# A change to a kernel

A Trainium2 kernel in Tile for eight cores. Each change is traced through the code before it is run; then its result is given, and at the end why.

## The inputs

From the reference program:

~~~python
kernel_name = 'mk_conv_preact_d2_conv_nchw384_25aa02'
def setup_float32(seed: int = 0):
    np.random.seed(seed)
    _w = jnp.asarray
    def _rec_inputs():
        import jax
        import jax.numpy as jnp
        _gk = jax.random.key(0)
        x = -0.0001538 + 1 * jax.random.normal(jax.random.fold_in(_gk, 1), (4, 384, 64, 64), jnp.float32)
        return x
    x = _rec_inputs()
    def _L0_conv_setup():
        import jax, jax.numpy as jnp
        import numpy as np
        DIM = 384
        D_STATE = 16
        D_CONV = 4
        EXPAND = 2
        D_INNER = EXPAND * DIM
        DT_RANK = DIM // 16
        B_SZ, H_SP, W_SP = (4, 64, 64)
        def _silu(v):
            return v * jax.nn.sigmoid(v)
        key = jax.random.key(0)
        ks = jax.random.split(key, 12)
        s = lambda k, shape, scale: jax.random.normal(k, shape, dtype=jnp.float32) * scale
        x = jax.random.normal(ks[0], (B_SZ, DIM, H_SP, W_SP), dtype=jnp.float32)
        inputs = {'x': x, 'ln_w': jnp.ones((DIM,), jnp.float32), 'ln_b': jnp.zeros((DIM,), jnp.float32), 'in_proj_w': s(ks[1], (2 * D_INNER, DIM), DIM ** (-0.5)), 'conv_w': s(ks[2], (D_INNER, 1, D_CONV), D_CONV ** (-0.5)), 'conv_b': s(ks[3], (D_INNER,), 0.02), 'x_proj_w': s(ks[4], (DT_RANK + 2 * D_STATE, D_INNER), D_INNER ** (-0.5)), 'dt_w': s(ks[5], (D_INNER, DT_RANK), DT_RANK ** (-0.5)), 'dt_b': s(ks[6], (D_INNER,), 0.5) - 4.0, 'A_log': jnp.log(jnp.broadcast_to(jnp.arange(1, D_STATE + 1, dtype=jnp.float32), (D_INNER, D_STATE))), 'D': jnp.ones((D_INNER,), jnp.float32), 'out_proj_w': s(ks[7], (DIM, D_INNER), D_INNER ** (-0.5))}
        return inputs
    _L0_conv_all = _L0_conv_setup()
    _L0_conv_in = {k: v for k, v in _L0_conv_all.items() if k in ('ln_w', 'ln_b', 'in_proj_w', 'conv_w', 'conv_b', 'x_proj_w', 'dt_w', 'dt_b', 'A_log', 'D', 'out_proj_w', )}
    del _L0_conv_all
    def _L1_conv_setup():
        import jax, jax.numpy as jnp
        import numpy as np
        K, P, S, HEADS = (3, 1, 2, 12)
        key = jax.random.key(0)
        ks = jax.random.split(key, 6)
        B, C, H, W = (8, 384, 64, 64)
        k4h = K ** 4 * HEADS
        return {'x': jax.random.normal(ks[0], (B, C, H, W), jnp.float32), 'attn_w': jax.random.normal(ks[1], (k4h, C), jnp.float32) * 0.02, 'attn_b': jnp.zeros((k4h,), jnp.float32), 'conv_w': jax.random.normal(ks[2], (K * K * C, C), jnp.float32) * np.sqrt(2.0 / (K * K * C)), 'proj_w': jax.random.normal(ks[3], (C, C), jnp.float32) * 0.02, 'proj_b': jnp.zeros((C,), jnp.float32)}
    _L1_conv_all = _L1_conv_setup()
    _L1_conv_in = {k: v for k, v in _L1_conv_all.items() if k in ('attn_w', 'attn_b', 'conv_w', 'proj_w', 'proj_b', )}
    del _L1_conv_all
    return {
        "x": x,
        "L0_conv_ln_w": _L0_conv_in["ln_w"],
        "L0_conv_ln_b": _L0_conv_in["ln_b"],
        "L0_conv_in_proj_w": _L0_conv_in["in_proj_w"],
        "L0_conv_conv_w": _L0_conv_in["conv_w"],
        "L0_conv_conv_b": _L0_conv_in["conv_b"],
        "L0_conv_x_proj_w": _L0_conv_in["x_proj_w"],
        "L0_conv_dt_w": _L0_conv_in["dt_w"],
        "L0_conv_dt_b": _L0_conv_in["dt_b"],
        "L0_conv_A_log": _L0_conv_in["A_log"],
        "L0_conv_D": _L0_conv_in["D"],
        "L0_conv_out_proj_w": _L0_conv_in["out_proj_w"],
        "L1_conv_attn_w": _L1_conv_in["attn_w"],
        "L1_conv_attn_b": _L1_conv_in["attn_b"],
        "L1_conv_conv_w": _L1_conv_in["conv_w"],
        "L1_conv_proj_w": _L1_conv_in["proj_w"],
        "L1_conv_proj_b": _L1_conv_in["proj_b"],
    }
def setup_inputs():
    return {k: jnp.asarray(v).astype(jnp.bfloat16) for k, v in setup_float32(0).items()}
~~~

## The kernel

This version passes the check below. Parts that the changes do not touch are left out, as marked.

~~~python
import numpy as np
import concourse.bass as bass
from concourse import mybir
from concourse.kernels.custom_comms import collective
BF = mybir.dt.bfloat16
F32 = mybir.dt.float32
ALU = mybir.AluOpType
ACT = mybir.ActivationFunctionType
AX = mybir.AxisListType
ET = mybir.EngineType
T = 512
NCH = 8
NS = 16
HEADS = 12
PAIRS = [[0, 1], [2, 3], [4, 5], [6, 7]]
def input_shard_spec():
    return {
        "x": (("core_a", "core_b"), None, None, None),
        "L0_conv_dt_w": ("hbm", None),
        "L0_conv_dt_b": ("hbm",),
        "L0_conv_A_log": ("hbm", None),
        "L0_conv_D": ("hbm",),
        "L0_conv_out_proj_w": (None, "hbm"),
    }
def _bf16(a):
    import ml_dtypes
    return np.asarray(a, dtype=np.float32).astype(ml_dtypes.bfloat16)
def kernel(tc, ins, outs):
# ... lines 29 to 31 left out
    V, S, G, PE = nc.vector, nc.scalar, nc.gpsimd, nc.tensor
    pid = sync.partition_id()
    hb = pid % 2
# ... lines 35 to 45 left out
    P_d = [nc.dram_tensor(f"part{k}", [384, T], BF, kind="Internal") for k in range(NCH)]
    R_d = [nc.dram_tensor(f"red{k}", [384, T], BF, kind="Internal") for k in range(NCH)]
    C_d = [nc.dram_tensor(f"cst{k}", [NS, T], BF, kind="Internal") for k in range(NCH)]
    attnT_d = nc.dram_tensor("attnT_d", [128, 3, 972], BF, kind="Internal")
    convT_d = nc.dram_tensor("convT_d", [9, 128, 3, 384], BF, kind="Internal")
    projT_d = nc.dram_tensor("projT_d", [128, 3, 384], BF, kind="Internal")
    X1_d = nc.dram_tensor("x1pad", [384, 68 * 64], BF, kind="Internal")
    with tc.sbuf_pool(name="keep", bufs=1) as keep:
        ident = keep.tile([128, 128], BF, name="ident")
        sync.dma_start(out=ident[:], in_=ident_d[:, :])
        flags = keep.tile([128, 4], F32, name="flags")
        sync.dma_start(out=flags[:], in_=flag_d[bass.ds(hb, 1), :, :].rearrange("a p f -> p (a f)"))
        ones_col = keep.tile([128, 1], BF, name="ones_col")
        V.memset(ones_col[:], 1.0)
        ones_row = keep.tile([1, 128], BF, name="ones_row")
        V.memset(ones_row[:], 1.0)
        onesm = keep.tile([128, 128], BF, name="onesm")
        V.memset(onesm[:], 1.0)
        epsc = keep.tile([128, 1], F32, name="epsc")
        V.memset(epsc[:], 1e-5)
        st2 = keep.tile([128, 3, NCH, 6], F32, name="st2")
        def gn_coeffs(pool, psum, mv, tag):
            gmask = pool.tile([128, 3, 384], F32, name=f"gmask_{tag}")
            sync.dma_start(out=gmask[:], in_=gmask_d[:, :, :].rearrange("t p c -> p t c"))
            e = pool.tile([128, 3, 2], F32, name=f"e_{tag}")
            sq = pool.tile([128, 3], F32, name=f"sq_{tag}")
            V.tensor_tensor(sq[:], mv[:, :, 0], mv[:, :, 0], ALU.mult)
            V.tensor_copy(e[:, :, 0], mv[:, :, 0])
            V.tensor_tensor(e[:, :, 1], mv[:, :, 1], sq[:], ALU.add)
            gp = psum.tile([128, 512], F32, name="m")
            for ct in range(3):
                for kt in range(3):
                    PE.matmul(gp[:, 2 * ct:2 * ct + 2], gmask[:, kt, 128 * ct:128 * ct + 128], e[:, kt, :],
                              start=(kt == 0), stop=(kt == 2))
            g = pool.tile([128, 3, 2], F32, name=f"g_{tag}")
            V.tensor_scalar(g[:].rearrange("p a b -> p (a b)"), gp[:, 0:6], 1.0 / 12.0, None, ALU.mult)
            var = pool.tile([128, 3], F32, name=f"var_{tag}")
            V.tensor_tensor(sq[:], g[:, :, 0], g[:, :, 0], ALU.mult)
            V.tensor_tensor(var[:], g[:, :, 1], sq[:], ALU.subtract)
            V.tensor_scalar(var[:], var[:], 0.0, None, ALU.max)
            std = pool.tile([128, 3], F32, name=f"std_{tag}")
            S.activation(std[:], var[:], ACT.Sqrt, bias=epsc[:])
            s = pool.tile([128, 3], F32, name=f"s_{tag}")
            V.reciprocal(s[:], std[:])
            b = pool.tile([128, 3], F32, name=f"b_{tag}")
            V.tensor_tensor(b[:], g[:, :, 0], s[:], ALU.mult)
            V.tensor_scalar(b[:], b[:], -1.0, None, ALU.mult)
            return s, b
        with tc.sbuf_pool(name="mw", bufs=1) as mw:
            inT = mw.tile([128, 3, 1152], BF, name="inT")
            wb = mw.tile([128, 9], F32, name="wb")
            xpT = mw.tile([128, 6, 56], BF, name="xpT")
            dtT = mw.tile([24, 384], BF, name="dtT")
            outT = mw.tile([128, 3, 384], BF, name="outT")
            cdiag = mw.tile([128, 6, 4, 128], BF, name="cdiag")
            convb = mw.tile([128, 6], F32, name="convb")
            dtb = mw.tile([128, 3], F32, name="dtb")
            aneg = mw.tile([128, 3, NS], F32, name="aneg")
            ddiag = mw.tile([128, 3, 128], BF, name="ddiag")
            fident = mw.tile([128, 128], BF, name="fident")
            sb1 = mw.tile([128, 6], F32, name="sb1")
            rstd = mw.tile([128, 32], BF, name="rstd")
            maskI = mw.tile([128, 128, 4], BF, name="maskI")
            V.tensor_copy(maskI[:], ident[:].unsqueeze(2).to_broadcast([128, 128, 4]))
            V.tensor_scalar(fident[:], ident[:], flags[:, 0:1], None, ALU.mult)
            with tc.sbuf_pool(name="pw", bufs=1) as pw, tc.psum_pool(name="pps", bufs=4) as pps:
                lnw = pw.tile([128, 3], BF, name="lnw")
                sync.dma_start(out=lnw[:], in_=ins["L0_conv_ln_w"].rearrange("(t p) -> p t", p=128))
                lnb = pw.tile([128, 3], BF, name="lnb")
                sync.dma_start(out=lnb[:], in_=ins["L0_conv_ln_b"].rearrange("(t p) -> p t", p=128))
                lnw32 = pw.tile([128, 3], F32, name="lnw32")
                V.tensor_copy(lnw32[:], lnw[:])
                wn = pw.tile([128, 9, 384], BF, name="wn")
                W = ins["L0_conv_in_proj_w"]
# ... lines 120 to 122 left out
                xpn = pw.tile([56, 2, 384], BF, name="xpn")
                for i, off in enumerate((hb * 384, (1 - hb) * 384)):
                    sync.dma_start(out=xpn[:, i, :], in_=ins["L0_conv_x_proj_w"][:, bass.ds(off, 384)])
                cwn = pw.tile([128, 6, 4], BF, name="cwn")
                cbn = pw.tile([128, 6], BF, name="cbn")
# ... lines 128 to 132 left out
                dtn = pw.tile([128, 3, 24], BF, name="dtn")
                sync.dma_start(out=dtn[:], in_=ins["L0_conv_dt_w"].rearrange("(t p) r -> p t r", p=128))
                dtbn = pw.tile([128, 3], BF, name="dtbn")
                sync.dma_start(out=dtbn[:], in_=ins["L0_conv_dt_b"].rearrange("(t p) -> p t", p=128))
                aln = pw.tile([128, 3, NS], BF, name="aln")
                sync.dma_start(out=aln[:], in_=ins["L0_conv_A_log"].rearrange("(t p) n -> p t n", p=128))
                dn = pw.tile([128, 3], BF, name="dn")
                sync.dma_start(out=dn[:], in_=ins["L0_conv_D"].rearrange("(t p) -> p t", p=128))
                on = pw.tile([128, 3, 384], BF, name="on")
                sync.dma_start(out=on[:], in_=ins["L0_conv_out_proj_w"].rearrange("(t p) d -> p t d", p=128))
                g_all = pw.tile([128, 3, 4096], BF, name="g_all")
# ... lines 144 to 147 left out
                st1 = pw.tile([128, 3, 8, 6], F32, name="st1")
                mv1 = pw.tile([128, 3, 2], F32, name="mv1")
# ... lines 150 to 156 left out
                gsq = pw.tile([128, 3, 4096], BF, name="gsq")
# ... lines 158 to 165 left out
                lnp = pps.tile([128, 512], F32, name="m")
# ... lines 167 to 172 left out
                mu = pw.tile([128, 64], F32, name="mu")
                V.tensor_scalar(mu[:], lnp[:, 0:64], 1.0 / 384.0, None, ALU.mult)
                mu2 = pw.tile([128, 32], F32, name="mu2")
# ... lines 176 to 178 left out
                sd = pw.tile([128, 32], F32, name="sd")
# ... lines 180 to 182 left out
                wT = pw.tile([128, 3, 1152], BF, name="wT")
                wS = pw.tile([128, 3, 1152], BF, name="wS")
                for ct in range(3):
                    for a, b in ((0, 5), (5, 9)):
                        tp = pps.tile([128, 1024], BF, name="m")
# ... lines 188 to 191 left out
                wbp = pps.tile([128, 512], F32, name="m")
# ... lines 193 to 197 left out
                for e0 in range(0, 1152, 384):
                    cm = pps.tile([128, 512], F32, name="m")
# ... lines 200 to 204 left out
                tp = pps.tile([128, 1024], BF, name="m")
# ... lines 206 to 208 left out
                tp = pps.tile([128, 1024], BF, name="m")
# ... lines 210 to 212 left out
                for j in range(3):
                    tp = pps.tile([128, 1024], BF, name="m")
# ... lines 215 to 217 left out
                cw32 = pw.tile([128, 6, 4], F32, name="cw32")
# ... lines 219 to 221 left out
                d32 = pw.tile([128, 3], F32, name="d32")
# ... lines 223 to 236 left out
            ):
                state = {}
                hs = [[mw.tile([128, T], BF, name=f"h{j}_{n}") for n in range(NS)] for j in range(3)]
                xbprev = {}
                def l1_weights():
                    aw = ins["L1_conv_attn_w"].rearrange("(hp q) c -> q hp c", q=9)
                    for q in range(9):
                        t = ma.tile([128, 384], BF, name="wload")
                        sync.dma_start(out=t[0:108, :], in_=aw[q])
                        tp = psm.tile([128, 1024], BF, name="m")
                        for ct in range(3):
                            PE.transpose(tp[:, 128 * ct:128 * ct + 108], t[0:108, 128 * ct:128 * ct + 128], ident[0:108, 0:108])
                        w = ma.tile([128, 3, 128], BF, name="wst")
# ... lines 250 to 252 left out
                    for k in range(9):
                        for ot in range(3):
                            t = ma.tile([128, 384], BF, name="wload")
                            r0 = 384 * k + 128 * ot
                            sync.dma_start(out=t[:], in_=ins["L1_conv_conv_w"][r0:r0 + 128, :])
                            tp = psm.tile([128, 1024], BF, name="m")
                            for ct in range(3):
                                PE.transpose(tp[:, 128 * ct:128 * ct + 128], t[:, 128 * ct:128 * ct + 128], ident[:])
                            w = ma.tile([128, 3, 128], BF, name="wst")
# ... lines 262 to 264 left out
                    for ot in range(3):
                        t = ma.tile([128, 384], BF, name="wload")
                        sync.dma_start(out=t[:], in_=ins["L1_conv_proj_w"][128 * ot:128 * ot + 128, :])
                        tp = psm.tile([128, 1024], BF, name="m")
                        for ct in range(3):
                            PE.transpose(tp[:, 128 * ct:128 * ct + 128], t[:, 128 * ct:128 * ct + 128], ident[:])
                        w = ma.tile([128, 3, 128], BF, name="wst")
# ... lines 272 to 274 left out
                def phase_a(k):
# ... lines 276 to 278 left out
                    rp = psm.tile([128, 512], F32, name="m")
# ... lines 280 to 283 left out
                    rb = ma.tile([128, T], BF, name="rb")
                    S.copy(rb[:], rp[:])
                    xo = ma.tile([128, 3, T], BF, name="xo")
                    sync.dma_start(out=xo[:], in_=xin[:, :, t0:t0 + T].rearrange("t p f -> p t f"))
                    d["xo"] = xo
                    xr = ma.tile([128, 3, T], BF, name="xr", bufs=1)
# ... lines 290 to 294 left out
                    for i in range(6):
                        p = psm.tile([128, 512], F32, name="m")
                        for ct in range(3):
                            PE.matmul(p[:], inT[:, ct, 128 * i:128 * i + 128], xr[:, ct, :], start=(ct == 0), stop=(ct == 2))
                        xt = ma.tile([128, T], BF, name=f"xb{i}")
# ... lines 300 to 304 left out
                    for i in range(6):
                        p = psm.tile([128, 512], F32, name="m")
# ... lines 307 to 315 left out
                        xct = ma.tile([128, T], BF, name=f"xc{i}", bufs=2 if i < 3 else 1)
# ... lines 317 to 322 left out
                    for j in range(3):
                        p = psm.tile([128, 512], F32, name="m")
                        for ct in range(3):
                            PE.matmul(p[:], inT[:, ct, 768 + 128 * j:896 + 128 * j], xr[:, ct, :], start=(ct == 0), stop=(ct == 2))
                        zt = ma.tile([128, T], BF, name=f"sz{j}")
# ... lines 328 to 330 left out
                    p = psm.tile([128, 512], F32, name="m")
                    for i in range(6):
                        PE.matmul(p[0:56, :], xpT[:, i, :], xc[i][:], start=(i == 0), stop=(i == 5))
                    xd = ma.tile([56, T], BF, name="xd")
# ... lines 335 to 337 left out
                    for h in range(4):
                        cb = ma.tile([128, 4, T], BF, name="cb", bufs=6)
                        sync.dma_start(out=cb[:], in_=C_d[k][4 * h:4 * h + 4, :].unsqueeze(0).to_broadcast([128, 4, T]))
                        d["cb"].append(cb)
                    bp = psm.tile([128, 1024], BF, name="m")
                    for tb in range(4):
                        PE.transpose(bp[:, 64 * tb:64 * tb + 56], xd[:, 128 * tb:128 * tb + 128], ident[0:56, 0:56])
                    bt = ma.tile([128, 4, NS], BF, name="bt")
                    V.tensor_copy(bt[:], bp[:, 0:256].rearrange("p (a b) -> p a b", b=64)[:, :, 24:40])
                    d["D"] = []
                    for h in range(4):
                        row = []
                        for tb in range(4):
                            dg = ma.tile([128, 128, 4], BF, name=f"dg{tb}", bufs=6)
# ... lines 352 to 357 left out
                    for j in range(3):
                        p = psm.tile([128, 512], F32, name="m")
                        PE.matmul(p[:], dtT[:, 128 * j:128 * j + 128], xd[0:24, :], start=True, stop=True)
                        dtt = ma.tile([128, T], BF, name=f"dt{j}")
                        S.activation(dtt[:], p[:], ACT.Softplus, bias=dtb[:, j:j + 1])
                        d["dt"].append(dtt)
                        u = ma.tile([128, T], BF, name=f"u{j}", bufs=1)
# ... lines 365 to 367 left out
                    uT = ma.tile([128, 4, 384], BF, name="uT")
                    for tb in range(0, 4, 2):
                        tp = psm.tile([128, 1024], BF, name="m")
# ... lines 371 to 377 left out
                def scans(k):
                    d = state[k]
                    yg, yps = [], []
                    for j in range(3):
                        yp = psy.tile([128, 512], F32, name=f"y{j}")
                        PE.matmul(yp[:], ddiag[:, j, :], d["xc"][j][:], start=True, stop=False)
                        yps.append(yp)
                    for n in range(NS):
                        for j in range(3):
                            a = ms.tile([128, T], F32, name="a", bufs=6)
                            S.activation(a[:], d["dt"][j][:], ACT.Exp, scale=aneg[:, j, n:n + 1])
                            bp = psb.tile([128, 512], F32, name="b")
# ... lines 390 to 394 left out
                            hc = ms.tile([128, T], BF, name="hc", bufs=4)
# ... lines 396 to 398 left out
                    for j in range(3):
                        g = ms.tile([128, T], BF, name=f"yg{j}", bufs=1)
# ... lines 401 to 403 left out
                    po = ms.tile([128, 3, T], BF, name="po", bufs=1)
                    for ct in range(3):
                        p = psm.tile([128, 512], F32, name="m")
# ... lines 407 to 412 left out
                    xs = ms.tile([128, 3, T], BF, name="xs", bufs=1)
# ... lines 414 to 418 left out
                zt = keep.tile([128, 3, 192], BF, name="zt")
# ... lines 420 to 423 left out
                with tc.manual_schedule(engines={ET.Activation}):
# ... lines 425 to 427 left out
                    for k in range(NCH):
                        pa = phase_a(k + 1) if k + 1 < NCH else iter(())
                        for i, _ in enumerate(scans(k)):
                            if i % 4 == 3 and i >= 3:
                                next(pa, None)
                            if i % 8 == 5 and k >= 1:
                                next(lw, None)
                        for _ in pa:
                            pass
                    for _ in lw:
                        pass
        with (
            tc.sbuf_pool(name="l1", bufs=1) as l1,
        ):
            projT = l1.tile([128, 3, 384], BF, name="projT")
            xf = l1.tile([128, 3, 35, 64], BF, name="xf")
            o_all = l1.tile([128, 3, 9, 544], BF, name="o_all")
            fin = l1.tile([128, 4, 3, 512], BF, name="fin")
            projb = l1.tile([128, 3], BF, name="projb")
            projb32 = l1.tile([128, 3], F32, name="projb32")
            with tc.sbuf_pool(name="la", bufs=1) as la, tc.sbuf_pool(name="lw", bufs=2) as lwk:
                attnT = la.tile([128, 3, 972], BF, name="attnT")
                sync.dma_start(out=attnT[:], in_=attnT_d[:, :, :])
                convT = la.tile([128, 3, 9, 384], BF, name="convT")
                for k in range(9):
                    sync.dma_start(out=convT[:, :, k, :], in_=convT_d[k])
                sync.dma_start(out=projT[:], in_=projT_d[:, :, :])
                ab = la.tile([1, 972], BF, name="abload")
                sync.dma_start(out=ab[:], in_=ins["L1_conv_attn_b"].rearrange("(o f) -> o f", o=1))
                attnb = la.tile([1, 972], BF, name="attnb")
                V.tensor_copy(attnb[:].rearrange("o (q h) -> o q h", q=9), ab[:].rearrange("o (h q) -> o q h", q=9))
                sync.dma_start(out=projb[:], in_=ins["L1_conv_proj_b"].rearrange("(t p) -> p t", p=128))
                V.tensor_copy(projb32[:], projb[:])
                mv2 = l1.tile([128, 3, 2], F32, name="mv2")
                for ct in range(3):
                    V.bn_aggr(mv2[:, ct, :], st2[:, ct, :, :].rearrange("p a b -> p (a b)"))
                sync.dma_start(out=xf[:].rearrange("p t r w -> p t (r w)"),
                               in_=X1_d.rearrange("(t p) f -> p t f", p=128)[:, :, bass.ds(hb * 2048, 35 * 64)])
                xn = la.tile([128, 3, 35, 66], BF, name="xn")
                G.memset(xn[:], 0.0)
                bd = [la.tile([128, 9, 14, 108], BF, name=f"bd{i}") for i in range(1)]
                for t in bd:
                    G.memset(t[:], 0.0)
                vg = la.tile([128, 39, 384], BF, name="vg")
                pooled = la.tile([128, 3, 17, 32], BF, name="pooled")
                with tc.psum_pool(name="lps0", bufs=2) as lps0:
                    s2, b2 = gn_coeffs(l1, lps0, mv2, "l1")
                for ct in range(3):
                    V.tensor_scalar(xn[:, ct, :, 1:65], xf[:, ct, :, :], s2[:, ct:ct + 1], b2[:, ct:ct + 1], ALU.mult, ALU.add)
                V.tensor_scalar(xn[:, :, 0, :], xn[:, :, 0, :], flags[:, 1:2], None, ALU.mult)
                for ct in range(3):
                    t1 = lwk.tile([128, 17, 64], BF, name="t1")
                    V.tensor_tensor(t1[:], xn[:, ct, 1:34:2, 1:65], xn[:, ct, 2:35:2, 1:65], ALU.add)
                    V.tensor_tensor(pooled[:, ct, :, :], t1[:, :, 0:64:2], t1[:, :, 1:64:2], ALU.add)
                pf = pooled[:].rearrange("p t r w -> p t (r w)")
                with (
                    tc.psum_pool(name="psl", bufs=1) as psl,
                    tc.psum_pool(name="psv", bufs=2) as psv,
                    tc.psum_pool(name="pso", bufs=2) as pso,
                ):
                    scale = float(32 ** -0.5)
                    def vconv(r0, nr):
                        m = 32 * nr
                        vt = lwk.tile([128, 9, 384], BF, name="vt")
                        for q in range(9):
                            ki, kj = q // 3, q % 3
                            p = psv.tile([128, 512], F32, name="v")
                            for ct in range(3):
                                for r in range(nr):
                                    PE.matmul(p[32 * r:32 * r + 32, 0:384], xn[:, ct, 2 * (r0 + r) + ki, kj:kj + 63:2],
                                              convT[:, ct, q, :], start=(ct == 0), stop=(ct == 2),
                                              tile_position=(0, 32 * r), skip_group_check=True)
                            if q % 2:
                                V.tensor_copy(vt[0:m, q, :], p[0:m, 0:384])
                            else:
                                S.copy(vt[0:m, q, :], p[0:m, 0:384])
                        pos0 = 32 * r0
                        pos = pos0
                        while pos < pos0 + m:
                            g = pos // 14
                            e = min(14 * g + 14, pos0 + m)
                            i0 = pos - 14 * g
                            sync.dma_start(out=vg[9 * i0:9 * i0 + 9 * (e - pos), g, :], in_=vt[pos - pos0:e - pos0, :, :])
                            pos = e
                    def attn(tl):
                        p0 = 126 * tl
                        m = min(126, 544 - p0)
                        lg = psl.tile([128, 1024], F32, name="lg")
                        for a, b in ((0, 512), (512, 972)):
                            for ct in range(3):
                                PE.matmul(lg[0:m, a:b], pf[:, ct, p0:p0 + m], attnT[:, ct, a:b], start=(ct == 0), stop=False)
                            PE.matmul(lg[0:m, a:b], ones_row[:, 0:m], attnb[:, a:b], start=False, stop=True)
                        mx = lwk.tile([128, 108], F32, name="mx")
                        V.tensor_reduce(mx[0:m, :], lg[0:m, 0:972].rearrange("p (q h) -> p h q", q=9), axis=AX.X, op=ALU.max)
                        sb = lwk.tile([128, 9, 108], F32, name="sb")
                        V.tensor_tensor(sb[0:m], lg[0:m, 0:972].rearrange("p (q h) -> p q h", q=9),
                                        mx[0:m, :].unsqueeze(1).to_broadcast([m, 9, 108]), ALU.subtract)
                        ex = lwk.tile([128, 9, 108], BF, name="ex")
                        S.activation(ex[0:m], sb[0:m], ACT.Exp, scale=scale)
                        sm = lwk.tile([128, 108], F32, name="sm")
                        V.tensor_reduce(sm[0:m, :], ex[0:m].rearrange("p q h -> p h q"), axis=AX.X, op=ALU.add)
                        rc = lwk.tile([128, 108], F32, name="rc")
                        V.reciprocal(rc[0:m, :], sm[0:m, :])
                        if tl == 4:
                            V.tensor_scalar(rc[0:m, :], rc[0:m, :], flags[0:m, 2:3], None, ALU.mult)
                        rcb = lwk.tile([128, 108], BF, name="rcb")
                        V.tensor_copy(rcb[0:m, :], rc[0:m, :])
                        at = lwk.tile([128, 9, 108], BF, name="at")
                        V.tensor_tensor(at[0:m], ex[0:m], rcb[0:m, :].unsqueeze(1).to_broadcast([m, 9, 108]), ALU.mult)
                        ng = (m + 13) // 14
                        for i in range(14):
                            cnt = len(range(i, m, 14))
                            if not cnt:
                                continue
                            for gg in range(cnt):
                                sync.dma_start(out=bd[0][9 * i:9 * i + 9, gg, i, :],
                                               in_=at[i + 14 * gg:i + 14 * gg + 1, :, :])
                        for gg in range(ng):
                            g = 9 * tl + gg
                            np_ = min(14, m - 14 * gg)
                            op = pso.tile([128, 3, 128], F32, name="o")
                            for h in range(HEADS):
                                hr = 32 * (h % 4)
                                PE.matmul(op[hr:hr + 32, h // 4, 0:9 * np_], vg[0:9 * np_, g, 32 * h:32 * h + 32],
                                          bd[0][0:9 * np_, gg, 0:np_, 9 * h:9 * h + 9], start=True, stop=True,
                                          tile_position=(0, hr), skip_group_check=True)
                            src = op[:, :, 0:9 * np_].rearrange("c t (i p) -> c t p i", p=9)
                            dst = o_all[:, :, :, 14 * g:14 * g + np_]
                            S.copy(dst, src)
                    vconv(0, 4)
                    for tl in range(5):
                        if tl < 4:
                            vconv(4 * tl + 4, 4 if tl < 3 else 1)
                        attn(tl)
            with tc.sbuf_pool(name="lg", bufs=1) as lgp, tc.psum_pool(name="psq", bufs=2) as psq:
                gat = lgp.tile([128, 4, 8, 3, 512], BF, name="gat", bufs=1)
                for rb in range(4):
                    m0 = 4 * rb
                    for ot in range(3):
                        p = psq.tile([128, 8, 64], F32, name="q")
                        mms = []
                        for ki in (1, 2, 0):
                            for kj in (1, 2, 0):
                                for ct in range(3):
                                    ms_ = m0 + (1 if ki == 0 else 0)
# ... lines 573 to 576 left out
                                    elif kj == 2:
                                        dst = p[:, ra:8:2, 1:64:2]
                                    else:
                                        rhs = rhs[:, :, 1:32]
                                        dst = p[:, ra:8:2, 1:62:2]
                                    mms.append((dst, projT[:, ct, 128 * ot:128 * ot + 128], rhs))
                        for n_, (o_, l_, r_) in enumerate(mms):
                            PE.matmul(o_, l_, r_, start=(n_ == 0), stop=(n_ == len(mms) - 1), skip_group_check=True)
                        V.scalar_tensor_tensor(fin[:, rb, ot, :], p[:].rearrange("p r w -> p (r w)"), projb32[:, ot:ot + 1],
                                               xf[:, ot, 1 + 8 * rb:9 + 8 * rb, :].rearrange("p r w -> p (r w)"),
                                               ALU.add, ALU.add)
                with tc.collective(replica_groups=[list(range(8))], shared_outs=[gat[:]], sems=4) as cc:
                    for rb in range(4):
                        inc = cc.remote_dma_broadcast_einops(
                            gat[:, rb].rearrange("p r t f -> p r (t f)"),
                            fin[:, rb].rearrange("p t f -> p (t f)"),
                            remote_sem=cc.sems[rb], repeat="R p f -> S p R f")
                        cc.wait_inc(cc.sems[rb], inc, acquire=[gat[:, rb]])
                for rb in range(4):
                    for b in range(4):
                        for hh in range(2):
                            r0 = 32 * hh + 8 * rb
                            sync.dma_start(
                                out=out[b, :, r0:r0 + 8, :].rearrange("(t p) h w -> p t (h w)", p=128),
                                in_=gat[:, rb, 2 * b + hh, :, :])
~~~

## The check

Each version is built for the chip and then run in the instruction-level simulator with its race detector on. The run must end, and the outputs must be finite and agree with the reference within bounds. A version can fail by a data race, a semaphore race, a deadlock, NaN or inf, wrong values, a read of memory that it has not written, or a refusal by the build. The simulator fills memory that was never written with NaN and refuses most reads of bytes that still belong to an earlier tile. Tile gives a tile its slot at its first write; tiles of one tag take their slots in the order in which the code first writes them, while other ready work may be reordered; a deadlock over slots is found when the kernel is built.

## Change 1, to the kernel above

~~~diff
--- before.py
+++ after.py
@@ -49,6 +49,13 @@
     attnT_d = nc.dram_tensor("attnT_d", [128, 3, 972], BF, kind="Internal")
     convT_d = nc.dram_tensor("convT_d", [9, 128, 3, 384], BF, kind="Internal")
     projT_d = nc.dram_tensor("projT_d", [128, 3, 384], BF, kind="Internal")
+    im = np.zeros((128, 14), np.float32)
+    for i in range(14):
+        im[9 * i:9 * i + 9, i] = 1.0
+    imask_d = nc.inline_tensor(im, name="imaskc")
+    v_d = nc.dram_tensor("v_d", [544, 9, 384], BF, kind="Internal")
+    at_d = nc.dram_tensor("at_d", [544, 9, 108], BF, kind="Internal")
+    gat_d = [nc.dram_tensor(f"gat{t}_d", [128, 8, 1536], BF, kind="Internal") for t in range(4)]
     X1_d = nc.dram_tensor("x1pad", [384, 68 * 64], BF, kind="Internal")
     with tc.sbuf_pool(name="keep", bufs=1) as keep:
         ident = keep.tile([128, 128], BF, name="ident")
@@ -437,131 +444,136 @@
                     for _ in lw:
                         pass
         with (
-            tc.sbuf_pool(name="l1", bufs=1) as l1,
+            tc.sbuf_pool(name="la", bufs=1) as la, tc.sbuf_pool(name="lw", bufs=2) as lwk,
         ):
-            projT = l1.tile([128, 3, 384], BF, name="projT")
-            xf = l1.tile([128, 3, 35, 64], BF, name="xf")
-            o_all = l1.tile([128, 3, 9, 544], BF, name="o_all")
-            fin = l1.tile([128, 4, 3, 512], BF, name="fin")
-            projb = l1.tile([128, 3], BF, name="projb")
-            projb32 = l1.tile([128, 3], F32, name="projb32")
-            with tc.sbuf_pool(name="la", bufs=1) as la, tc.sbuf_pool(name="lw", bufs=2) as lwk:
-                attnT = la.tile([128, 3, 972], BF, name="attnT")
-                sync.dma_start(out=attnT[:], in_=attnT_d[:, :, :])
-                convT = la.tile([128, 3, 9, 384], BF, name="convT")
-                for k in range(9):
-                    sync.dma_start(out=convT[:, :, k, :], in_=convT_d[k])
-                sync.dma_start(out=projT[:], in_=projT_d[:, :, :])
-                ab = la.tile([1, 972], BF, name="abload")
-                sync.dma_start(out=ab[:], in_=ins["L1_conv_attn_b"].rearrange("(o f) -> o f", o=1))
-                attnb = la.tile([1, 972], BF, name="attnb")
-                V.tensor_copy(attnb[:].rearrange("o (q h) -> o q h", q=9), ab[:].rearrange("o (h q) -> o q h", q=9))
-                sync.dma_start(out=projb[:], in_=ins["L1_conv_proj_b"].rearrange("(t p) -> p t", p=128))
-                V.tensor_copy(projb32[:], projb[:])
-                mv2 = l1.tile([128, 3, 2], F32, name="mv2")
+            projT = la.tile([128, 3, 384], BF, name="projT")
+            attnT = la.tile([128, 3, 972], BF, name="attnT")
+            convT = la.tile([128, 3, 9, 384], BF, name="convT")
+            xf = la.tile([128, 3, 35, 64], BF, name="xf")
+            xn = la.tile([128, 3, 35, 66], BF, name="xn")
+            o_all = la.tile([128, 3, 9, 544], BF, name="o_all")
+            projb = la.tile([128, 3], BF, name="projb")
+            projb32 = la.tile([128, 3], F32, name="projb32")
+            ab = la.tile([1, 972], BF, name="abload")
+            attnb = la.tile([1, 972], BF, name="attnb")
+            pooled = la.tile([128, 3, 17, 32], BF, name="pooled")
+            imask = la.tile([128, 14], F32, name="imask")
+            G.memset(xn[:], 0.0)
+            S.dma_start(out=attnT[:], in_=attnT_d[:, :, :])
+            for k in range(9):
+                (sync, S)[k % 2].dma_start(out=convT[:, :, k, :], in_=convT_d[k])
+            S.dma_start(out=projT[:], in_=projT_d[:, :, :])
+            S.dma_start(out=ab[:], in_=ins["L1_conv_attn_b"].rearrange("(o f) -> o f", o=1))
+            S.dma_start(out=projb[:], in_=ins["L1_conv_proj_b"].rearrange("(t p) -> p t", p=128))
+            S.dma_start(out=imask[:], in_=imask_d[:, :])
+            V.tensor_copy(attnb[:].rearrange("o (q h) -> o q h", q=9), ab[:].rearrange("o (h q) -> o q h", q=9))
+            V.tensor_copy(projb32[:], projb[:])
+            mv2 = la.tile([128, 3, 2], F32, name="mv2")
+            for ct in range(3):
+                V.bn_aggr(mv2[:, ct, :], st2[:, ct, :, :].rearrange("p a b -> p (a b)"))
+            sync.dma_start(out=xf[:].rearrange("p t r w -> p t (r w)"),
+                           in_=X1_d.rearrange("(t p) f -> p t f", p=128)[:, :, bass.ds(hb * 2048, 35 * 64)])
+            with tc.psum_pool(name="lps0", bufs=2) as lps0:
+                s2, b2 = gn_coeffs(la, lps0, mv2, "l1")
+            for r0, r1 in ((0, 9), (9, 35)):
                 for ct in range(3):
-                    V.bn_aggr(mv2[:, ct, :], st2[:, ct, :, :].rearrange("p a b -> p (a b)"))
-                sync.dma_start(out=xf[:].rearrange("p t r w -> p t (r w)"),
-                               in_=X1_d.rearrange("(t p) f -> p t f", p=128)[:, :, bass.ds(hb * 2048, 35 * 64)])
-                xn = la.tile([128, 3, 35, 66], BF, name="xn")
-                G.memset(xn[:], 0.0)
-                bd = [la.tile([128, 9, 14, 108], BF, name=f"bd{i}") for i in range(1)]
-                for t in bd:
-                    G.memset(t[:], 0.0)
-                vg = la.tile([128, 39, 384], BF, name="vg")
-                pooled = la.tile([128, 3, 17, 32], BF, name="pooled")
-                with tc.psum_pool(name="lps0", bufs=2) as lps0:
-                    s2, b2 = gn_coeffs(l1, lps0, mv2, "l1")
+                    V.tensor_scalar(xn[:, ct, r0:r1, 1:65], xf[:, ct, r0:r1, :], s2[:, ct:ct + 1], b2[:, ct:ct + 1],
+                                    ALU.mult, ALU.add)
+                if r0 == 0:
+                    V.tensor_scalar(xn[:, :, 0, :], xn[:, :, 0, :], flags[:, 1:2], None, ALU.mult)
+                a0, a1 = (0, 4) if r0 == 0 else (4, 17)
                 for ct in range(3):
-                    V.tensor_scalar(xn[:, ct, :, 1:65], xf[:, ct, :, :], s2[:, ct:ct + 1], b2[:, ct:ct + 1], ALU.mult, ALU.add)
-                V.tensor_scalar(xn[:, :, 0, :], xn[:, :, 0, :], flags[:, 1:2], None, ALU.mult)
-                for ct in range(3):
-                    t1 = lwk.tile([128, 17, 64], BF, name="t1")
-                    V.tensor_tensor(t1[:], xn[:, ct, 1:34:2, 1:65], xn[:, ct, 2:35:2, 1:65], ALU.add)
-                    V.tensor_tensor(pooled[:, ct, :, :], t1[:, :, 0:64:2], t1[:, :, 1:64:2], ALU.add)
-                pf = pooled[:].rearrange("p t r w -> p t (r w)")
-                with (
-                    tc.psum_pool(name="psl", bufs=1) as psl,
-                    tc.psum_pool(name="psv", bufs=2) as psv,
-                    tc.psum_pool(name="pso", bufs=2) as pso,
-                ):
-                    scale = float(32 ** -0.5)
-                    def vconv(r0, nr):
-                        m = 32 * nr
-                        vt = lwk.tile([128, 9, 384], BF, name="vt")
-                        for q in range(9):
-                            ki, kj = q // 3, q % 3
-                            p = psv.tile([128, 512], F32, name="v")
-                            for ct in range(3):
-                                for r in range(nr):
-                                    PE.matmul(p[32 * r:32 * r + 32, 0:384], xn[:, ct, 2 * (r0 + r) + ki, kj:kj + 63:2],
-                                              convT[:, ct, q, :], start=(ct == 0), stop=(ct == 2),
-                                              tile_position=(0, 32 * r), skip_group_check=True)
-                            if q % 2:
-                                V.tensor_copy(vt[0:m, q, :], p[0:m, 0:384])
-                            else:
-                                S.copy(vt[0:m, q, :], p[0:m, 0:384])
-                        pos0 = 32 * r0
-                        pos = pos0
-                        while pos < pos0 + m:
-                            g = pos // 14
-                            e = min(14 * g + 14, pos0 + m)
-                            i0 = pos - 14 * g
-                            sync.dma_start(out=vg[9 * i0:9 * i0 + 9 * (e - pos), g, :], in_=vt[pos - pos0:e - pos0, :, :])
-                            pos = e
-                    def attn(tl):
-                        p0 = 126 * tl
-                        m = min(126, 544 - p0)
-                        lg = psl.tile([128, 1024], F32, name="lg")
-                        for a, b in ((0, 512), (512, 972)):
-                            for ct in range(3):
-                                PE.matmul(lg[0:m, a:b], pf[:, ct, p0:p0 + m], attnT[:, ct, a:b], start=(ct == 0), stop=False)
-                            PE.matmul(lg[0:m, a:b], ones_row[:, 0:m], attnb[:, a:b], start=False, stop=True)
-                        mx = lwk.tile([128, 108], F32, name="mx")
-                        V.tensor_reduce(mx[0:m, :], lg[0:m, 0:972].rearrange("p (q h) -> p h q", q=9), axis=AX.X, op=ALU.max)
-                        sb = lwk.tile([128, 9, 108], F32, name="sb")
-                        V.tensor_tensor(sb[0:m], lg[0:m, 0:972].rearrange("p (q h) -> p q h", q=9),
-                                        mx[0:m, :].unsqueeze(1).to_broadcast([m, 9, 108]), ALU.subtract)
-                        ex = lwk.tile([128, 9, 108], BF, name="ex")
-                        S.activation(ex[0:m], sb[0:m], ACT.Exp, scale=scale)
-                        sm = lwk.tile([128, 108], F32, name="sm")
-                        V.tensor_reduce(sm[0:m, :], ex[0:m].rearrange("p q h -> p h q"), axis=AX.X, op=ALU.add)
-                        rc = lwk.tile([128, 108], F32, name="rc")
-                        V.reciprocal(rc[0:m, :], sm[0:m, :])
-                        if tl == 4:
-                            V.tensor_scalar(rc[0:m, :], rc[0:m, :], flags[0:m, 2:3], None, ALU.mult)
-                        rcb = lwk.tile([128, 108], BF, name="rcb")
-                        V.tensor_copy(rcb[0:m, :], rc[0:m, :])
-                        at = lwk.tile([128, 9, 108], BF, name="at")
-                        V.tensor_tensor(at[0:m], ex[0:m], rcb[0:m, :].unsqueeze(1).to_broadcast([m, 9, 108]), ALU.mult)
-                        ng = (m + 13) // 14
-                        for i in range(14):
-                            cnt = len(range(i, m, 14))
-                            if not cnt:
-                                continue
-                            for gg in range(cnt):
-                                sync.dma_start(out=bd[0][9 * i:9 * i + 9, gg, i, :],
-                                               in_=at[i + 14 * gg:i + 14 * gg + 1, :, :])
-                        for gg in range(ng):
-                            g = 9 * tl + gg
-                            np_ = min(14, m - 14 * gg)
-                            op = pso.tile([128, 3, 128], F32, name="o")
-                            for h in range(HEADS):
-                                hr = 32 * (h % 4)
-                                PE.matmul(op[hr:hr + 32, h // 4, 0:9 * np_], vg[0:9 * np_, g, 32 * h:32 * h + 32],
-                                          bd[0][0:9 * np_, gg, 0:np_, 9 * h:9 * h + 9], start=True, stop=True,
-                                          tile_position=(0, hr), skip_group_check=True)
-                            src = op[:, :, 0:9 * np_].rearrange("c t (i p) -> c t p i", p=9)
-                            dst = o_all[:, :, :, 14 * g:14 * g + np_]
-                            S.copy(dst, src)
-                    vconv(0, 4)
-                    for tl in range(5):
-                        if tl < 4:
-                            vconv(4 * tl + 4, 4 if tl < 3 else 1)
-                        attn(tl)
-            with tc.sbuf_pool(name="lg", bufs=1) as lgp, tc.psum_pool(name="psq", bufs=2) as psq:
-                gat = lgp.tile([128, 4, 8, 3, 512], BF, name="gat", bufs=1)
-                for rb in range(4):
+                    t1 = lwk.tile([128, 13, 64], BF, name="t1")
+                    V.tensor_tensor(t1[:, 0:a1 - a0, :], xn[:, ct, 1 + 2 * a0:1 + 2 * a1:2, 1:65],
+                                    xn[:, ct, 2 + 2 * a0:2 + 2 * a1 - 1:2, 1:65], ALU.add)
+                    V.tensor_tensor(pooled[:, ct, a0:a1, :], t1[:, 0:a1 - a0, 0:64:2], t1[:, 0:a1 - a0, 1:64:2], ALU.add)
+            pf = pooled[:].rearrange("p t r w -> p t (r w)")
+            with (
+                tc.psum_pool(name="psl", bufs=1) as psl,
+                tc.psum_pool(name="psv", bufs=2) as psv,
+                tc.psum_pool(name="pso", bufs=2) as pso,
+                tc.psum_pool(name="psq", bufs=2) as psq,
+                tc.collective(replica_groups=[list(range(8))], shared_outs=[g_[:, :, :] for g_ in gat_d], sems=4) as cc,
+            ):
+                scale = float(32 ** -0.5)
+                def vconv(tl):
+                    r0, nr = 4 * tl, (4 if tl < 4 else 1)
+                    m = 32 * nr
+                    vt = lwk.tile([128, 9, 384], BF, name="vt")
+                    for q in range(9):
+                        ki, kj = q // 3, q % 3
+                        p = psv.tile([128, 512], F32, name="v")
+                        for ct in range(3):
+                            for r in range(nr):
+                                PE.matmul(p[32 * r:32 * r + 32, 0:384], xn[:, ct, 2 * (r0 + r) + ki, kj:kj + 63:2],
+                                          convT[:, ct, q, :], start=(ct == 0), stop=(ct == 2),
+                                          tile_position=(0, 32 * r), skip_group_check=True)
+                        if q % 2:
+                            V.tensor_copy(vt[0:m, q, :], p[0:m, 0:384])
+                        else:
+                            S.copy(vt[0:m, q, :], p[0:m, 0:384])
+                    sync.dma_start(out=v_d[128 * tl:128 * tl + m], in_=vt[0:m])
+                def attn(tl):
+                    p0 = 128 * tl
+                    m = min(128, 544 - p0)
+                    lg = psl.tile([128, 1024], F32, name="lg")
+                    for a, b in ((0, 512), (512, 972)):
+                        for ct in range(3):
+                            PE.matmul(lg[0:m, a:b], pf[:, ct, p0:p0 + m], attnT[:, ct, a:b], start=(ct == 0), stop=False)
+                        PE.matmul(lg[0:m, a:b], ones_row[:, 0:m], attnb[:, a:b], start=False, stop=True)
+                    mx = lwk.tile([128, 108], F32, name="mx")
+                    V.tensor_reduce(mx[0:m, :], lg[0:m, 0:972].rearrange("p (q h) -> p h q", q=9), axis=AX.X, op=ALU.max)
+                    sb = lwk.tile([128, 9, 108], F32, name="sb", bufs=1)
+                    V.tensor_tensor(sb[0:m], lg[0:m, 0:972].rearrange("p (q h) -> p q h", q=9),
+                                    mx[0:m, :].unsqueeze(1).to_broadcast([m, 9, 108]), ALU.subtract)
+                    ex = lwk.tile([128, 9, 108], BF, name="ex", bufs=1)
+                    S.activation(ex[0:m], sb[0:m], ACT.Exp, scale=scale)
+                    sm = lwk.tile([128, 108], F32, name="sm")
+                    V.tensor_reduce(sm[0:m, :], ex[0:m].rearrange("p q h -> p h q"), axis=AX.X, op=ALU.add)
+                    rc = lwk.tile([128, 108], F32, name="rc")
+                    V.reciprocal(rc[0:m, :], sm[0:m, :])
+                    if tl == 4:
+                        V.tensor_scalar(rc[0:m, :], rc[0:m, :], flags[0:m, 2:3], None, ALU.mult)
+                    rcb = lwk.tile([128, 108], BF, name="rcb")
+                    V.tensor_copy(rcb[0:m, :], rc[0:m, :])
+                    at = lwk.tile([128, 9, 108], BF, name="at")
+                    V.tensor_tensor(at[0:m], ex[0:m], rcb[0:m, :].unsqueeze(1).to_broadcast([m, 9, 108]), ALU.mult)
+                    sync.dma_start(out=at_d[p0:p0 + m], in_=at[0:m])
+                def regroup(tl):
+                    vg = lwk.tile([128, 9, 384], BF, name="vg")
+                    ag = lwk.tile([128, 9, 108], BF, name="ag")
+                    q0 = 126 * tl
+                    if tl == 4:
+                        V.memset(ag[:, 2, :], 0.0)
+                    for dst, src, eng in ((ag, at_d, S), (vg, v_d, sync)):
+                        ng, rem = (9, 0) if tl < 4 else (2, 12)
+                        eng.dma_start(out=dst[0:126, 0:ng, :],
+                                      in_=src[q0:q0 + 14 * ng].rearrange("(g i) q f -> (i q) g f", i=14))
+                        if rem:
+                            eng.dma_start(out=dst[0:9 * rem, ng, :],
+                                          in_=src[q0 + 14 * ng:q0 + 14 * ng + rem].rearrange("i q f -> (i q) f"))
+                    return vg, ag
+                def mix(tl, vg, ag):
+                    bd = lwk.tile([128, 14, 9, 108], BF, name="bd", bufs=1)
+                    ng = 9 if tl < 4 else 3
+                    for i in range(14):
+                        if i % 4 == 3:
+                            S.activation(bd[0:126, i, 0:ng, :], ag[0:126, 0:ng, :], ACT.Copy, scale=imask[0:126, i:i + 1])
+                        else:
+                            V.tensor_scalar(bd[0:126, i, 0:ng, :], ag[0:126, 0:ng, :], imask[0:126, i:i + 1], None, ALU.mult)
+                    for gg in range(ng):
+                        g0 = 126 * tl + 14 * gg
+                        np_ = min(14, 544 - g0)
+                        op = pso.tile([128, 3, 128], F32, name="o")
+                        for h in range(HEADS):
+                            hr = 32 * (h % 4)
+                            PE.matmul(op[hr:hr + 32, h // 4, 0:9 * np_], vg[0:9 * np_, gg, 32 * h:32 * h + 32],
+                                      bd[0:9 * np_, 0:np_, gg, 9 * h:9 * h + 9], start=True, stop=True,
+                                      tile_position=(0, hr), skip_group_check=True)
+                        src = op[:, :, 0:9 * np_].rearrange("c t (i p) -> c t p i", p=9)
+                        S.copy(o_all[:, :, :, g0:g0 + np_], src)
+                def project(rb):
+                    fin = lwk.tile([128, 3, 512], BF, name="fin")
                     m0 = 4 * rb
                     for ot in range(3):
                         p = psq.tile([128, 8, 64], F32, name="q")
@@ -582,20 +594,33 @@
                                     mms.append((dst, projT[:, ct, 128 * ot:128 * ot + 128], rhs))
                         for n_, (o_, l_, r_) in enumerate(mms):
                             PE.matmul(o_, l_, r_, start=(n_ == 0), stop=(n_ == len(mms) - 1), skip_group_check=True)
-                        V.scalar_tensor_tensor(fin[:, rb, ot, :], p[:].rearrange("p r w -> p (r w)"), projb32[:, ot:ot + 1],
+                        V.scalar_tensor_tensor(fin[:, ot, :], p[:].rearrange("p r w -> p (r w)"), projb32[:, ot:ot + 1],
                                                xf[:, ot, 1 + 8 * rb:9 + 8 * rb, :].rearrange("p r w -> p (r w)"),
                                                ALU.add, ALU.add)
-                with tc.collective(replica_groups=[list(range(8))], shared_outs=[gat[:]], sems=4) as cc:
-                    for rb in range(4):
-                        inc = cc.remote_dma_broadcast_einops(
-                            gat[:, rb].rearrange("p r t f -> p r (t f)"),
-                            fin[:, rb].rearrange("p t f -> p (t f)"),
-                            remote_sem=cc.sems[rb], repeat="R p f -> S p R f")
-                        cc.wait_inc(cc.sems[rb], inc, acquire=[gat[:, rb]])
-                for rb in range(4):
+                    return cc.remote_dma_broadcast_einops(
+                        gat_d[rb].rearrange("p r f -> p r f"), fin[:].rearrange("p t f -> p (t f)"),
+                        remote_sem=cc.sems[rb], repeat="R p f -> S p R f")
+                def store(rb, inc):
+                    cc.wait_inc(cc.sems[rb], inc, acquire=[gat_d[rb][:, :, :]])
                     for b in range(4):
                         for hh in range(2):
                             r0 = 32 * hh + 8 * rb
-                            sync.dma_start(
+                            (sync, S)[hh].dma_start(
                                 out=out[b, :, r0:r0 + 8, :].rearrange("(t p) h w -> p t (h w)", p=128),
-                                in_=gat[:, rb, 2 * b + hh, :, :])
+                                in_=gat_d[rb][:, 2 * b + hh, :].rearrange("p (t f) -> p t f", t=3))
+                incs = {}
+                attn(0)
+                vconv(0)
+                pend = regroup(0)
+                for tl in range(5):
+                    if tl < 4:
+                        attn(tl + 1)
+                        vconv(tl + 1)
+                    nxt = regroup(tl + 1) if tl < 4 else None
+                    mix(tl, *pend)
+                    pend = nxt
+                    if tl >= 1:
+                        incs[tl - 1] = project(tl - 1)
+                    if tl >= 2:
+                        store(tl - 2, incs[tl - 2])
+                store(3, incs[3])
~~~

### Trace

1. Hunks in order.
- Hunk 1 adds `imask_d` (128x14 constant), and DRAM `v_d` [544,9,384], `at_d` [544,9,108] and four `gat_d` [128,8,1536].
- Hunk 2 replaces pool `l1` by `la` and `lwk`. It moves some loads to the ACT queue and splits `xn`/`pooled` into rows 0-9 and 9-35.
- It moves `attn` from 126-position tiles to 128-position tiles, routes `vt` and `at` through DRAM, and adds `regroup` and `mix`. `bd` becomes [128,14,9,108].
- `project` takes `fin` from a two-slot tag. Psum pools `psl`, `psv`, `pso` and `psq` are open together.
- Hunk 3 makes the broadcast land in `gat_d[rb]`, with `store` waiting on `cc.sems[rb]`, and adds the driver loop.

2. Does SBUF fit? In `la`: projT 2304, attnT 5832, convT 20736, xf 13440, xn 13860, o_all 29376, ab and attnb 3888, pooled 3264, gmask 4608, for about 97.5 KB with small tiles. In `lwk`: vt 13824, t1 3328, vg 13824, bd 27216, fin 6144, sb 3888, at 3888, ag 3888, ex 1944 and small ones, about 81 KB. With `keep` the sum is near 182 KB, well below the 208 KiB that the Trainium skill gives as usable on the SBUF page.

3. Do the PSUM banks fit? `lg` is 4096 bytes, two banks. `v`, `o` and `q` take two each. That is eight of eight, and `lps0` is closed before they open. An `op` tile is 1536 bytes, within one bank.

4. Is the split of `pooled` right? First trip a0=0, a1=4: rows `1:9:2` are 1,3,5,7 and `2:9:2` are 2,4,6,8, all below r1=9. Second trip: `9:35:2` is 9..33 and `10:35:2` is 10..34, 13 rows each, matching `t1` 13. Row 0 is masked only in the first trip, and the second does not rewrite it. Closed.

5. Are the DRAM rows written before they are regrouped? `regroup(0)` reads 0..125; `attn(0)` and `vconv(0)` wrote 0..127. `regroup(2)` reads 252..377 after tile 2 wrote 256..383. `regroup(4)` reads 504..531 and 532..543; tiles 3 and 4 wrote 384..511 and 512..543. Every write precedes its read in the code, and Tile adds the semaphore wait, which the DMA page of the Trainium skill requires between dependent DMAs.

6. Does `(i q) g f` address dim 0 properly? In `v_d` the i step is 9*384 and the q step 384, so they merge to one dim of 126 with step 384. The SBUF side has partitions 0..125 in dim 0. Closed for both.

7. Is any byte of `ag` read unwritten in tl=4? `mix` reads `ag[0:126, 0:3, :]`. Groups 0 and 1 are full. Group 2 gets partitions 0..107 by DMA, and `V.memset(ag[:, 2, :], 0.0)` covers 108..125 earlier. `vg` is read only at `0:9 * np_` = 108 there. Closed.

8. Is the block diagonal correct? `im[9 * i:9 * i + 9, i] = 1.0` keeps partition (i,q) only in column i. `bd[0:9 * np_, 0:np_, gg, 9 * h:9 * h + 9]` yields columns (i,p), read back as `(i p) -> p i`. All of `bd` in use is rewritten each tile, so no stale group remains. The ACT Copy with `imask` as scale is a per-partition pointer, an operand form that ACTIVATE takes.

9. Can slots deadlock? `regroup(1)` takes the second `vg`/`ag` slots before `mix(0)`; `regroup(2)` comes after `mix(0)` in the code, which frees the first. `bd` has one slot, written and read within one `mix`. `fin` of rb=2 reuses rb=0's slot after that broadcast has read it. No cycle appears; the sending side of the broadcast is the library's to track.

10. Does `project` read unfinished `o_all`? It runs for rb=tl-1 after `mix(tl)`. Its highest row is 4*rb+4, hence positions below 128*rb+160. For rb=0 that is 160 against 252 written. For rb=3 it is 544 against 544. Closed.

11. Is the broadcast wait kept? `store` calls `cc.wait_inc(cc.sems[rb], inc, acquire=...)` before its loads of `gat_d[rb]`, and each rb has its own semaphore. The order is project(1), then store(0) on all cores, so no core waits for a send not yet issued. Whether the library takes DRAM in `shared_outs` the Trainium skill does not say.

12. Does the mask in `attn` still match its partitions? Before: `p0 = 126 * tl`, so for tl=4 p0=504 and m=40. Partitions 0..7 held positions 504..511, the end of pooled row 15; partitions 8..39 held 512..543, row 16. Now p0=512 and m=32, so partitions 0..31 are all row 16. The line `flags[0:m, 2:3]` is unchanged, and no hunk touches the flag constant.

13. What must column 2 hold? Row 16 of core half 1 is pooled row 32 of 32, outside the image, so it must be zeroed there. Row 15 is real and must survive. A correct 126-position tiling therefore needs 1 on partitions 0..7 and, for half 1, 0 on 8..39. The defining lines are left out; this is inferred from the use. With that constant, positions 512..519 are now multiplied by 1 on half 1 and stay alive.

14. Where does that go? For rb=3, `ms_ = m0 + 1` for ki==0 brings row 16 into local output row 31. Its values come from `xn` rows 32..34, row 32 being the real image row 63, so they are not zero. Eight false positions reach about 16 columns of image row 63, in all 384 channels of every batch image. With v near 0.47, weights near 1/9 with three real taps, and a projection gain near 0.39, the error is roughly 0.03 to 0.07 typical and several times that at peak, on outputs near 1. It is finite. A loose global norm could miss it; an elementwise bound would not.

15. Weighing: space, banks, DRAM hand-over, slots and semaphores close. The one fault found is the stale partition mask after the move from 126 to 128 positions, the same on every schedule if the constant is as inferred. The forecast is finite wrong values, with real doubt from the unseen constant and the size of the bound.

Verdict before the run: it gives wrong values (chance of passing: 45 in 100).

### Result

The version passed the check.

## Why change 1 passed

A near version read memory that it had not written, or went out of bounds:

~~~text
concourse.bass_interp.WorkerFailure: Worker process crashed during simulation: 1 (exit code 1), 3 (exit code 1), 4 (exit code 1), 5 (exit code 1), 6 (exit code 1), 7 (exit code 1), 8 (exit code 1)
Worker 1 raised RuntimeError: Attempt to read data for sbuf tensor ag_9041 (id: 1450) accessed memory that's potentially conflicting with
- ag_8304 (line 544, id: 1426)
(The other workers' errors are in this exception's `raised`, and on stderr.)
~~~

From that version to this one (the hunks that bear on the fault; 2 others are left out):

~~~diff
--- before.py
+++ after.py
@@ -539,20 +539,18 @@
                     at = lwk.tile([128, 9, 108], BF, name="at")
                     V.tensor_tensor(at[0:m], ex[0:m], rcb[0:m, :].unsqueeze(1).to_broadcast([m, 9, 108]), ALU.mult)
-                    sync.dma_start(out=at_d[tl][0:m], in_=at[0:m])
+                    sync.dma_start(out=at_d[p0:p0 + m], in_=at[0:m])
                 def regroup(tl):
                     vg = lwk.tile([128, 9, 384], BF, name="vg")
                     ag = lwk.tile([128, 9, 108], BF, name="ag")
                     q0 = 126 * tl
-                    for dst, src in ((vg, v_d), (ag, at_d)):
-                        for g in range(9 if tl < 4 else 3):
-                            pos, end = q0 + 14 * g, min(q0 + 14 * g + 14, 544)
-                            while pos < end:
-                                e = min(end, 128 * (pos // 128) + 128)
-                                i0 = pos - q0 - 14 * g
-                                b0 = pos % 128
-                                (sync, S)[g % 2].dma_start(
-                                    out=dst[9 * i0:9 * (i0 + e - pos), g, :],
-                                    in_=src[pos // 128][b0:b0 + e - pos].rearrange("i q f -> (i q) f"))
-                                pos = e
+                    if tl == 4:
+                        V.memset(ag[:, 2, :], 0.0)
+                    for dst, src, eng in ((ag, at_d, S), (vg, v_d, sync)):
+                        ng, rem = (9, 0) if tl < 4 else (2, 12)
+                        eng.dma_start(out=dst[0:126, 0:ng, :],
+                                      in_=src[q0:q0 + 14 * ng].rearrange("(g i) q f -> (i q) g f", i=14))
+                        if rem:
+                            eng.dma_start(out=dst[0:9 * rem, ng, :],
+                                          in_=src[q0 + 14 * ng:q0 + 14 * ng + rem].rearrange("i q f -> (i q) f"))
                     return vg, ag
                 def mix(tl, vg, ag):
~~~

The easiest place to break is the last tile. There `ng, rem = (9, 0) if tl < 4 else (2, 12)` gives group 2 only 12 positions, so its DMA fills partitions 0 to 107. `mix` sets `ng = 9 if tl < 4 else 3` and reads `ag[0:126, 0:ng, :]`, so it also reads partitions 108 to 125 of group 2.

In this version `V.memset(ag[:, 2, :], 0.0)` is written before the DMA into the same group. Tile keeps that order, so each byte read belongs to this tile.

The near version had no such memset. Its loop stopped at `min(q0 + 14 * g + 14, 544)` and left the same 18 partitions unwritten. Its message says a read of `ag_9041` met bytes that still belong to `ag_8304`. With two slots for `ag`, the fifth tile reuses the third's slot, so the pair is likely `regroup(4)` and `regroup(2)`. The rule comes from the check: most reads of an earlier tile's bytes are refused.

The mixing matmul uses only `0:9 * np_`, 108 partitions in that group. The stale values would reach no result, so on a chip the near fault should be harmless (not run).

Elsewhere, `v_d` and `at_d` rows are stored before `regroup` loads them, and `store` loads `gat_d[rb]` under `acquire=[gat_d[rb][:, :, :]]`.

The trace in hindsight. Step 7 had already closed the place that decided the near run. Step 11 closed rightly but for a wrong reason: `cc.wait_inc` only declares the coming count and holds no engine. The later loads of `gat_d[rb]` wait for it, and they may well wait for a peer that has not yet sent. The forecast went wrong in steps 13 to 15, built on `flags[0:m, 2:3]`.

Step 13 took it that the column holds 1 on partitions 0 to 7 for half 1. The defining lines are left out and no hunk changes them. One conclusion does follow from the printed code. The old tile needs those eight partitions to be 1, since they are row 15, while the new one needs 0, since they are row 16. One column cannot suit both exactly on half 1, yet both versions passed.

So either this version keeps eight false positions or the passing kernel dropped eight real ones, and the check tolerates it. The runs do not say which.

Step 14's own estimate gave the warning: a small error in about 16 columns of one row, which it said a global norm could miss. Step 15 still ranked that as failure, without asking whether the kernel that passes could carry the mirror error. The one fault that the trace found is thus undecided for this version.

To carry over. When a regroup leaves the last group partly filled, compare the partitions its DMA writes with those the next instruction reads, not just those the matmul uses. When a tile's start moves under an unchanged per-partition mask, work out what both the old and the new tiling demand of it, and weigh the error's reach before forecasting wrong values.
